# A change to a kernel

A Trainium2 kernel in raw Bass. Each change is traced through the code before it is run; then its result is given, and at the end why.

## The inputs

From the reference program:

~~~python
kernel_name = 'mk_macaron_d1_jaxref_r8_9c7f76'
~~~

The reference program's inputs, by name, type and shape:

~~~text
L0_attn_hidden_states: float32 [16, 256, 128]
L0_attn_attention_mask: int32 [4, 512]
L0_attn_Wk: float32 [128, 128]
L0_attn_bk: float32 [128]
L0_attn_Wka: float32 [128, 128]
L0_attn_bka: float32 [128]
L0_attn_Wv: float32 [128, 128]
L0_attn_bv: float32 [128]
L0_attn_gamma: float32 [128]
L0_attn_beta: float32 [128]
L0_ffn_w1_w: float32 [512, 128]
L0_ffn_w1_s: float32 [512]
L0_ffn_w2_w: float32 [512, 128]
L0_ffn_w2_s: float32 [512]
L0_ffn_h1_w: float32 [512, 512]
L0_ffn_h1_s: float32 [512]
L0_ffn_h2_w: float32 [512, 512]
L0_ffn_h2_s: float32 [512]
L0_ffn_w3_w: float32 [128, 512]
L0_ffn_w3_s: float32 [128]
~~~

## The kernel

This version passes the check below. Parts that the changes do not touch are left out, as marked.

~~~python
from contextlib import ExitStack
import concourse.bass as bass
from concourse import mybir
P = 128
F32 = mybir.dt.float32
F32R = mybir.dt.float32r
I32 = mybir.dt.int32
U16 = mybir.dt.uint16
ALU = mybir.AluOpType
ACT = mybir.ActivationFunctionType
AX_X = mybir.AxisListType.X
TOK = 512
SUB = TOK // P
ACT_Z = 2
EPS = 1e-5
WARM_UP = 10
VEC = {"s1": (0, 4), "s2": (4, 4), "sh1": (8, 4), "sh2": (12, 4), "s3": (16, 1),
       "gamma": (17, 1), "beta": (18, 1), "bk": (19, 1), "bka": (20, 1), "bv": (21, 1)}
NVEC = 22
START = {
    "PE": (
        "",
        "t p1.0 p1.1 p1.2 p1.3 flag:sum",
    ),
    "ACT": (
        "hi:w1 hi:w2 zwait z",
        "t hi:h1.0 hi:h1.1 tanh.0 hi:h1.2 tanh.1 high1.0 tanh.2 high1.1 tanh.3 high1.2 high1.3",
    ),
    "DVE": (
        "stats aggr veps bits:w1 bits:w2 bits:h1.0 norm",
        "bits:h1.1 bits:h1.2 bits:h1.3 bits:h2.0 bits:h2.1 bits:h2.2 gate.0 up.0 gate.1 up.1 bits:h2.3 bits:w3 "
        "flag:raise gate.2 up.2 flag:copy gate.3 up.3 low1.3 stats aggr veps",
    ),
}
FIRST_STEP = {
    "PE": "p2a.0 p2a.1 p2b.0 p2b.1 p2.2 t p2.3 p1.0 p1.1 p1.2 p1.3 p3.0 p3.1 p3.2 p3.3",
    "ACT": "gelu2.0 high2.0 gelu2.1 1:zwait 1:z high2.1 t gelu2.2 high2.2 tanh.0 gelu2.3 high2.3 tanh.1 high1.0 "
           "tanh.2 high1.1 tanh.3 gelu3.0 high1.2 high3.0 gelu3.1 high1.3 high3.1 zwait gelu3.2 z high3.2 gelu3.3 "
           "high3.3",
    "DVE": "low2.0 1:norm low2.1 t low2.2 gate.0 up.0 low2.3 gate.1 up.1 low1.0 gate.2 up.2 low1.1 gate.3 up.3 "
           "stats low3.0 low1.2 aggr low1.3 veps low3.1 low3.2 norm low3.3",
}
ORDER = {
    "PE": (
        "p2.0 p2.1 t p2.2 p1.0 p1.1 p2.3 a:t p1.2 p4 p1.3 a:keys p3.0 p3.1 dt a:logits p3.2 p3.3",
        "t p2.0 p2.1 p1.0 p1.1 p4 p2.2 a:values p2.3 b:t dt p1.2 p1.3 a:dt p3.0 b:keys p3.1 p3.2 p3.3 "
# ... lines 47 to 50 left out
    "ACT": (
        "gelu2.0 t high2.0 gelu2.1 high2.1 a:zwait gelu2.2 tanh.0 a:z high2.2 tanh.1 gelu2.3 a:t tanh.2 "
        "high1.0 zwait high2.3 high1.1 z tanh.3 high1.2 p4 a:keys gelu3.0 high1.3 high3.0 gelu3.1 a:logits "
        "high3.1 gelu3.2 gelu3.3 high3.2 high3.3",
        "t b:zwait gelu2.0 gelu2.1 b:z high2.0 tanh.0 high2.1 gelu2.2 p4 tanh.1 high2.2 gelu2.3 high1.0 b:t "
        "high1.1 high2.3 tanh.2 tanh.3 b:keys gelu3.0 high1.2 gelu3.1 high3.0 high3.1 high1.3 gelu3.2 "
        "high3.2 zwait gelu3.3 high3.3 b:logits z",
        "gelu2.0 p4 high2.0 gelu2.1 t high2.1 tanh.0 gelu2.2 high2.2 tanh.1 gelu2.3 high1.0 high2.3 high1.1 "
        "tanh.2 gelu3.0 high3.0 tanh.3 gelu3.1 high3.1 high1.2 gelu3.2 high3.2 high1.3 gelu3.3 zwait "
        "high3.3 z",
        "gelu2.0 t gelu2.1 high2.0 high2.1 tanh.0 gelu2.2 high2.2 gelu2.3 high2.3 tanh.1 tanh.2 high1.0 "
        "gelu3.0 zwait high1.1 p4 high3.0 gelu3.1 tanh.3 high1.2 high3.1 gelu3.2 high1.3 high3.2 gelu3.3 z "
        "high3.3",
    ),
# ... lines 65 to 78 left out
POOL_FIRST = 3
AHEAD = {"stats": 2, "aggr": 2, "veps": 2, "norm": 2, "zwait": 2, "z": 2, "t": 1, "p1": 1, "tanh": 1, "gate": 1,
         "up": 1, "high1": 1, "low1": 1, "p4": -1, "dt": -1}
def macaron_block(nc, x, w1t, w2t, h1t, h2t, w3t, wkt, wkat, wvt, vecs, out, seq):
    D = wkt.shape[0]
    ntok = x.shape[1] // D * P
    HID = w1t.shape[1]
    MC = HID // P
    NT = ntok // TOK
    NB = ntok // P
    SCALE = float(D) ** -0.5
    assert D == P and TOK % seq == 0
    with ExitStack() as ctx:
        def sb(name, shape, dt=F32):
            return ctx.enter_context(nc.sbuf_tensor(name, shape, dt))
        def bank(name):
            return ctx.enter_context(nc.psum_tensor(name, [P, TOK], F32))
        def sem(name):
            return ctx.enter_context(nc.semaphore(name))
        x_sb = sb("x_sb", [P, 2 * NB * D])
        vec = sb("vec", [P, NVEC])
        names = {"w1": (1, HID), "w2": (1, HID), "h1": (MC, HID), "h2": (MC, HID), "w3": (MC, D)}
        raw = {n: sb(f"raw_{n}", [P, k * m]) for n, (k, m) in names.items()}
# ... lines 102 to 106 left out
        ones = sb("ones", [P, seq])
        half = sb("half", [P, SUB])
        s1_half = sb("s1_half", [P, MC])
        s12_half = sb("s12_half", [P, MC])
        s3_half = sb("s3_half", [P, 1])
        bka_s = sb("bka_s", [P, 1])
        parts = [(n, k) for n in ("w1", "w2", "h1", "h2", "w3") for k in range(MC if n[0] == "h" else 1)]
        bits = sb("bits", [P, len(parts)])
        inexact = sb("inexact", [P, 1])
        flag_i = sb("flag_i", [P, 1], I32)
        stats = sb("stats", [P, SUB, 6])
        mv = sb("mv", [P, SUB, 2])
        veps = sb("veps", [P, SUB])
        fence = sb("fence", [P, 1])
# ... lines 121 to 125 left out
        xn_first = sb("xn_first", [P, TOK])
        xn_hi = sb("xn_hi", [P, TOK], F32R)
        xn_lo = sb("xn_lo", [P, TOK], F32R)
        tanh_b = [sb(f"tanh_{i}", [P, TOK]) for i in range(2)]
        gate_b = [sb(f"gate_{i}", [P, TOK]) for i in range(2)]
        full1 = [sb(f"full1_{i}", [P, TOK]) for i in range(2)]
# ... lines 132 to 144 left out
        gate_ps = [bank(f"gate_ps{i}") for i in range(2)]
        up_ps = [bank(f"up_ps{i}") for i in range(2)]
        hid_ps = [bank(f"hid_ps{i}") for i in range(2)]
        y_ps = bank("y_ps")
        xt_ps = bank("xt_ps")
        s_x0, s_x1t, s_xr, s_vec, s_w1, s_w2, s_w3, s_watt, s_out = (
            sem(n) for n in ("s_x0", "s_x1t", "s_xr", "s_vec", "s_w1", "s_w2", "s_w3", "s_watt", "s_out"))
        s_h1 = [sem(f"s_h1_{k}") for k in range(MC)]
        s_h2 = [sem(f"s_h2_{k}") for k in range(MC)]
        s_const = sem("s_const")
        s_small = sem("s_small")
        s_whi = {n: sem(f"s_whi_{n}") for n in names}
        s_bits = sem("s_bits")
        s_inexact = sem("s_inexact")
        s_bn, s_mv, s_ve, s_pow, s_z, s_t = (sem(n) for n in ("s_bn", "s_mv", "s_ve", "s_pow", "s_z", "s_t"))
        s_nmr, s_za = sem("s_nmr"), sem("s_za")
        s_xhi, s_xlo = sem("s_xhi"), sem("s_xlo")
        s_fps = sem("s_fps")
        s_flag = sem("s_flag")
        s_p1, s_tanh, s_gate, s_full1 = (sem(n) for n in ("s_p1", "s_tanh", "s_gate", "s_full1"))
# ... lines 165 to 169 left out
        s_ht, s_key, s_keysb, s_att, s_kw, s_val = (
            sem(n) for n in ("s_ht", "s_key", "s_keysb", "s_att", "s_kw", "s_val"))
        s_cs, s_rc, s_wg, s_wgk, s_pool, s_adelta, s_at, s_x2 = (
            sem(n) for n in ("s_cs", "s_rc", "s_wg", "s_wgk", "s_pool", "s_adelta", "s_at", "s_x2"))
        def loaded(n, k):
            return {"w1": s_w1, "w2": s_w2, "w3": s_w3, "h1": s_h1[k], "h2": s_h2[k]}[n]
        def part(of, n, k):
            return of[n][:, k * HID:(k + 1) * HID]
        def col(name, m=0):
            return vec[:, VEC[name][0] + m:VEC[name][0] + m + 1]
        def wblk(parts, name, k, m):
            n = names[name][1]
            return parts[name][:, k * n + m * P:k * n + (m + 1) * P]
        def xblk(t, j):
            return x_sb[:, bass.ds(t * TOK + j * P, P)]
        block = ctx.enter_context(nc.Block())
        @block.sync
        def _(eng):
            def xload(t0, t1, s):
                eng.dma_start(x_sb[:, t0 * TOK:t1 * TOK], x[:, t0 * TOK:t1 * TOK]).then_inc(s, 16)
            xload(0, 1, s_x0)
            for k in range(MC):
                eng.dma_start(raw["h1"][:, k * HID:(k + 1) * HID], h1t[:, k * HID:(k + 1) * HID]).then_inc(s_h1[k], 16)
            xload(1, 2, s_x1t)
            eng.wait_ge(s_h2[MC - 1], 16)
            eng.wait_ge(s_w3, 16)
            xload(2, NT, s_xr)
            for dst, src in ((wk, wkt), (wka, wkat), (wv, wvt)):
                eng.dma_start(dst[:, :], src).then_inc(s_watt, 16)
            with eng.Fori(0, NT) as t:
                eng.wait_ge(s_x1, t + (NT + 1))
                eng.dma_start(out[:, bass.ds(t * TOK, TOK)],
                              x_sb[:, bass.ds(t * TOK + NT * TOK, TOK)]).then_inc(s_out, 16)
            eng.wait_ge(s_out, 16 * NT)
        @block.gpsimd
        def _(eng):
            for s in (s_adelta, s_x2, s_wgk, s_za, s_xlo):
                eng.sem_inc(s, 1)
            eng.memset(ident[:, :], 0.0).then_inc(s_const, 1)
            eng.memset(ones[:, :], 1.0).then_inc(s_const, 1)
            eng.memset(half[:, :], -0.5).then_inc(s_const, 1)
            eng.wait_ge(s_const, 3)
            eng.affine_select(out=ident[:, :], in_=ident[:, :], compare_op=ALU.not_equal, fill=1.0,
                              base=0, pattern=[[-1, P]], channel_multiplier=1).then_inc(s_const, 1)
            def norm(n):
                eng.wait_ge(s_ve, n + 1)
                eng.wait_ge(s_za, n + 1)
                eng.tensor_tensor(rstd[:, :], veps[:, :], half[:, :], ALU.pow).then_inc(s_pow, 1)
                eng.wait_ge(s_pow, n + 1)
                eng.tensor_tensor(nmr[:, :], neg_mean[:, :], rstd[:, :], ALU.mult).then_inc(s_nmr, 1)
            def hi(n, k):
                eng.wait_ge(loaded(n, k), 16)
                eng.tensor_copy(part(whi, n, k), part(raw, n, k)).then_inc(s_whi[n], 1)
            def low1(m):
                eng.wait_ge(s_hi[1], m + 1)
                eng.tensor_tensor(act_lo[1][:, m, :], full1[m % 2][:, :], act_hi[1][:, m, :].bitcast(F32),
                                  ALU.subtract).then_inc(s_lo[1], 1)
            norm(0)
            hi("h1", 3)
            hi("h2", 0)
            for m in range(POOL_FIRST):
                low1(m)
                hi("h2", m + 1)
            norm(1)
            hi("w3", 0)
            with eng.Fori(2, 3 * NT) as n:
                norm(n)
        GROUP, ATT = 3, 2
        FIRST = 2
        LOOPS = NT // ATT
        assert FIRST + GROUP * LOOPS + 2 == 2 * NT
        def schedule(engine, emit, start):
            def step(i, order, L):
                for item in order.split():
                    which, _, stage = item.rpartition(":")
                    stage, _, chunk = stage.partition(".")
                    chunk = int(chunk) if chunk else None
                    if which in ("hi", "bits", "flag"):
                        emit(which, chunk, stage, L)
                    elif which.isdigit():
                        emit(stage, chunk, int(which), L)
                    elif which and L is not None:
                        emit("att_" + stage, chunk, ATT * L + "ab".index(which), L)
                    elif not which:
                        t = i + AHEAD.get(stage, 0)
                        if not isinstance(t, int) or 0 <= t < 2 * NT:
                            emit(stage, chunk, t, L)
            eng, orders = {"PE": nc.tensor, "ACT": nc.scalar, "DVE": nc.vector}[engine], ORDER[engine]
            if start:
                step(-2, START[engine][0], None)
                step(-1, START[engine][1], None)
                return
            step(0, FIRST_STEP[engine], None)
            for i in range(1, FIRST):
                step(i, orders[GROUP], None)
            with eng.Fori(0, LOOPS) as L:
                for s in range(GROUP):
                    step(GROUP * L + (FIRST + s), orders[s], L)
            for i in range(2 * NT - 2, 2 * NT + 1):
                step(i, orders[GROUP], None)
        class Uses:
            def __init__(self, start, per_loop):
                self.n, self.per_loop, self.loop_base = start, per_loop, None
            def peek(self, L):
                if L is not None and self.loop_base is None:
                    self.loop_base = self.n
                if L is None and self.loop_base is not None:
                    assert self.n == self.loop_base + self.per_loop
                    self.n, self.loop_base = self.n + (LOOPS - 1) * self.per_loop, None
                return self.n if L is None else L * self.per_loop + self.n
            def next(self, L):
                n = self.peek(L)
                self.n += 1
                return n
        @block.tensor
        def _(eng):
            def products(ps, blocks, done, general, first=True, last=True):
                seq_ = []
                for name, k, m, hi, lo in blocks:
# ... lines 289 to 297 left out
                if done is not None:
                    mm.then_inc(done, 1)
            def layer(n, T, k, wait):
                c = MC * T + k + 1
                return ((act_hi[n][:, k, :], (s_hi[n], c) if wait else None),
                        (act_lo[n][:, k, :], (s_lo[n], c) if wait else None))
            def transpose4(dst, src, done):
                for j in range(SUB):
                    mm = eng.transpose(dst[:, j * P:(j + 1) * P], src[:, j * P:(j + 1) * P], ident[:, :])
                mm.then_inc(done, 1)
            def p1(T, m, general):
                c = MC * T + m
                if isinstance(T, int) and T == 1 and m == 0:
                    eng.wait_ge(s_whi["w1"], 1)
                    eng.wait_ge(s_whi["w2"], 1)
                eng.wait_ge(s_full1, c - 1)
                hi, lo = (xn_hi[:, :], (s_xhi, T + 1)), (xn_lo[:, :], (s_xlo, T + 1))
                if m > 0:
                    hi, lo = (hi[0], None), (lo[0], None)
                products(gate_ps[m % 2][:, :], [("w1", 0, m, hi, lo)], None, general)
                products(up_ps[m % 2][:, :], [("w2", 0, m, (hi[0], None), (lo[0], None))], s_p1, general)
            def p1_first(m):
                if m == 0:
                    eng.wait_ge(s_w1, 16)
                    eng.wait_ge(s_w2, 16)
                    eng.wait_ge(s_xhi, 1)
                if m >= 2:
                    eng.wait_ge(s_full1, m - 1)
                eng.matmul(gate_ps[m % 2][:, :], wblk(raw, "w1", 0, m), xn_first[:, :], start=True, stop=True)
                eng.matmul(up_ps[m % 2][:, :], wblk(raw, "w2", 0, m), xn_first[:, :], start=True,
                           stop=True).then_inc(s_p1, 1)
            def p23(n, T, m, general, ks=range(MC)):
                prev, w = (1, "h1") if n == 2 else (2, "h2")
                first, last = ks[0] == 0, ks[-1] == MC - 1
                if isinstance(T, int) and T == 0 and m == 0 and first:
                    eng.wait_ge(s_whi[w], MC)
                if not first:
                    pass
                elif n == 2 and m < 2:
                    if not (isinstance(T, int) and T == 0):
                        eng.wait_ge(s_gelu[3], MC * T - MC + m + 3)
                elif n == 3 and m < 2:
                    eng.wait_ge(s_gelu[2], MC * T + m + 3)
                else:
                    eng.wait_ge(s_gelu[n], MC * T + m - 1)
                products(hid_ps[m % 2][:, :], [(w, k, m, *layer(prev, T, k, wait=(m == 0))) for k in ks],
                         s_p[n] if last else None, general, first, last)
            def flag_sum():
                eng.wait_ge(s_inexact, 1)
                eng.matmul(y_ps[0:1, 0:1], inexact[:, 0:1], ones[:, 0:1], start=True, stop=True).then_inc(s_fps, 1)
            def stages(general, transposed, xt_reader):
                norms = Uses(transposed, GROUP + ATT)
                last = {"xt": xt_reader, "y": [(s_flag, 1)], "inside": False}
                def free(bank, reader):
                    for s, n in last[bank]:
                        eng.wait_ge(s, n)
                    last[bank] = [reader]
                def emit(stage, chunk, t, L):
                    if L is not None and not last["inside"]:
                        last.update(xt=[(s_xlo, GROUP * L + FIRST), (s_adelta, ATT * L + 1)],
                                    y=[(s_x1, GROUP * L + (FIRST - 1)), (s_x2, ATT * L + 1)], inside=True)
                    if L is None and last["inside"]:
                        last.update(xt=[(s_xlo, 2 * NT - 1), (s_adelta, NT + 1)],
                                    y=[(s_x1, 2 * NT - 3), (s_x2, NT + 1)], inside=False)
                    if stage == "flag":
                        flag_sum()
                    elif stage == "p1" and isinstance(t, int) and t == 0:
                        p1_first(chunk)
                    elif stage == "p1":
                        p1(t, chunk, general)
                    elif stage in ("p2a", "p2b"):
                        p23(2, t, chunk, general, range(0, 2) if stage == "p2a" else range(2, MC))
                    elif stage in ("p2", "p3"):
                        p23(int(stage[1]), t, chunk, general)
                    elif stage in ("t", "att_t"):
                        n = norms.next(L)
                        eng.wait_ge(s_z, n + 1)
                        eng.wait_ge(s_za, n + 2)
                        free("xt", (s_xlo if stage == "t" else s_ht, t + 1))
                        transpose4(xt_ps, z, s_t)
                    elif stage == "p4":
                        if isinstance(t, int) and t == 0:
                            eng.wait_ge(s_whi["w3"], 1)
                        free("y", (s_delta, t + 1))
                        products(y_ps[:, :], [("w3", k, 0, *layer(3, t, k, wait=True)) for k in range(MC)],
                                 s_p4, general)
                    elif stage == "dt":
                        free("y", (s_x1, t + 1))
                        transpose4(y_ps, delta, s_dt)
                    elif stage == "att_keys":
                        free("xt", (s_keysb, t + 1))
                        eng.wait_ge(s_watt, 48)
                        eng.matmul(xt_ps[:, :], wk[:, :], h_t[:, :], start=True, stop=True).then_inc(s_key, 1)
                    elif stage == "att_logits":
                        free("xt", (s_kw, t + 1))
                        eng.matmul(xt_ps[:, :], wka[:, :], keys[:, :], start=True, stop=True).then_inc(s_att, 1)
                    elif stage == "att_values":
                        free("xt", (s_adelta, t + 2))
                        eng.matmul(xt_ps[:, :], wv[:, :], h_t[:, :], start=True, stop=True).then_inc(s_val, 1)
                    elif stage == "att_dt":
                        eng.wait_ge(s_adelta, t + 2)
                        free("y", (s_x2, t + 2))
                        transpose4(y_ps, adelta, s_at)
                return emit
# ... lines 402 to 405 left out
            with eng.register("flag") as flag:
                eng.wait_ge(s_flag, 1)
                eng.reg_load(flag, flag_i[0:1, 0:1])
                with eng.If_eq(flag, 0):
                    schedule("PE", stages(False, 1, [(s_xhi, 1)]), False)
                with eng.Else():
                    schedule("PE", stages(True, 1, [(s_xhi, 1)]), False)
        @block.scalar
        def _(eng):
            eng.dma_start(vec[:, :], vecs).then_inc(s_vec, 16)
            eng.dma_start(raw["w1"][:, :], w1t).then_inc(s_w1, 16)
            eng.dma_start(raw["w2"][:, :], w2t).then_inc(s_w2, 16)
            for k in range(MC):
                eng.dma_start(raw["h2"][:, k * HID:(k + 1) * HID], h2t[:, k * HID:(k + 1) * HID]).then_inc(s_h2[k], 16)
            eng.dma_start(raw["w3"][:, :], w3t).then_inc(s_w3, 16)
            eng.wait_ge(s_const, 3)
            eng.activation(primed[:, :], half[:, 0:1], ACT.Gelu)
            def hi(n, k):
                eng.wait_ge(loaded(n, k), 16)
                eng.activation(part(whi, n, k), part(raw, n, k), ACT.Copy).then_inc(s_whi[n], 1)
            def tanh(T, m):
                c = MC * T + m
                if isinstance(T, int) and c == 0:
                    eng.wait_ge(s_small, 4)
                eng.wait_ge(s_p1, c + 1)
                if not (isinstance(T, int) and c < 2):
                    eng.wait_ge(s_gate, c - 1)
                eng.activation(tanh_b[m % 2][:, :], gate_ps[m % 2][:, :], ACT.Tanh,
                               scale=s1_half[:, m:m + 1]).then_inc(s_tanh, 1)
            def high1(T, m):
                eng.wait_ge(s_full1, MC * T + m + 1)
                eng.activation(act_hi[1][:, m, :], full1[m % 2][:, :], ACT.Copy).then_inc(s_hi[1], 1)
            def gelu(n, T, m):
                eng.wait_ge(s_p[n], MC * T + m + 1)
                if n == 2 and m < 2:
                    if not (isinstance(T, int) and T == 0):
                        eng.wait_ge(s_lo[3], MC * T - MC + m + 3)
                elif n == 3 and m < 2:
                    eng.wait_ge(s_lo[2], MC * T + m + 3)
                else:
                    eng.wait_ge(s_lo[n], MC * T + m - 1)
                eng.activation(full23[m % 2][:, :], hid_ps[m % 2][:, :], ACT.Gelu,
                               scale=col("sh1" if n == 2 else "sh2", m)).then_inc(s_gelu[n], 1)
            def high23(n, T, m):
                eng.wait_ge(s_gelu[n], MC * T + m + 1)
                eng.activation(act_hi[n][:, m, :], full23[m % 2][:, :], ACT.Copy).then_inc(s_hi[n], 1)
            def z_blocks(t):
                for j in range(ACT_Z):
                    zz = eng.activation(z[:, j * P:(j + 1) * P], xblk(t, j), ACT.Identity, bias=nmr[:, j:j + 1],
                                        scale=rstd[:, j:j + 1])
                zz.then_inc(s_za, 1)
            norms, z_norms = Uses(0, GROUP + ATT), Uses(0, GROUP + ATT)
            def emit(stage, chunk, t, L):
                if stage == "hi":
                    hi(t, chunk or 0)
                elif stage == "tanh":
                    tanh(t, chunk)
                elif stage == "high1":
                    high1(t, chunk)
                elif stage in ("zwait", "att_zwait"):
                    n = z_norms.next(L)
                    eng.wait_ge(s_nmr, n + 1)
                    if not isinstance(n, int) or n > 0:
                        eng.wait_ge(s_t, n)
                elif stage in ("z", "att_z"):
                    z_blocks(t)
                elif stage in ("gelu2", "gelu3"):
                    gelu(int(stage[-1]), t, chunk)
                elif stage in ("high2", "high3"):
                    high23(int(stage[-1]), t, chunk)
                elif stage == "p4":
                    eng.wait_ge(s_p4, t + 1)
                    eng.activation(delta[:, :], y_ps[:, :], ACT.Copy, scale=s3_half[:, 0:1]).then_inc(s_delta, 1)
                elif stage == "t":
                    eng.wait_ge(s_t, norms.next(L) + 1)
                    to = xn_first if isinstance(t, int) and t == 0 else xn_hi
                    eng.activation(to[:, :], xt_ps[:, :], ACT.Copy).then_inc(s_xhi, 1)
                elif stage == "att_t":
                    eng.wait_ge(s_t, norms.next(L) + 1)
                    eng.activation(h_t[:, :], xt_ps[:, :], ACT.Identity, bias=col("beta"),
                                   scale=col("gamma")).then_inc(s_ht, 1)
                elif stage == "att_keys":
                    eng.wait_ge(s_key, t + 1)
                    eng.wait_ge(s_wgk, t + 1)
                    eng.activation(keys[:, :], xt_ps[:, :], ACT.Identity, bias=col("bk")).then_inc(s_keysb, 1)
                elif stage == "att_logits":
                    eng.wait_ge(s_att, t + 1)
                    eng.activation(kw[:, :], xt_ps[:, :], ACT.Exp, bias=bka_s[:, 0:1],
                                   scale=SCALE).then_inc(s_kw, 1)
            schedule("ACT", emit, True)
            schedule("ACT", emit, False)
        @block.vector
        def _(eng):
            eng.wait_ge(s_vec, 16)
            eng.tensor_scalar(s1_half[:, :], vec[:, 0:MC], 0.5, None, ALU.mult).then_inc(s_small, 1)
            eng.tensor_scalar(s3_half[:, :], col("s3"), 0.5, None, ALU.mult).then_inc(s_small, 1)
            eng.tensor_scalar(bka_s[:, :], col("bka"), SCALE, None, ALU.mult).then_inc(s_small, 1)
            eng.wait_ge(s_small, 3)
            eng.tensor_tensor(s12_half[:, :], s1_half[:, :], vec[:, 4:4 + MC], ALU.mult).then_inc(s_small, 1)
            def or_bits(n, k):
                eng.wait_ge(loaded(n, k), 16)
                q = parts.index((n, k))
                low_halves = part(raw, n, k).bitcast(U16).rearrange("p (c two) -> p c two", two=2)[:, :, 0]
                eng.tensor_reduce(bits[:, q:q + 1], low_halves, AX_X, ALU.max).then_inc(s_bits, 1)
            def raise_flag():
                eng.wait_ge(s_bits, len(parts))
                eng.tensor_reduce(inexact[:, :], bits[:, :], AX_X, ALU.max).then_inc(s_inexact, 1)
            def copy_flag():
                eng.wait_ge(s_fps, 1)
                eng.tensor_copy(flag_i[0:1, :], y_ps[0:1, 0:1]).then_inc(s_flag, 1)
            def norm_stats(t):
                for j in range(SUB):
                    eng.bn_stats(stats[:, j, :], xblk(t, j)).then_inc(s_bn, 1)
            def norm_aggr(n):
                eng.wait_ge(s_bn, SUB * n + SUB)
                eng.memset(fence[:, :], 0.0)
                for j in range(SUB):
                    eng.bn_aggr(mv[:, j, :], stats[:, j, :]).then_inc(s_mv, 1)
            def norm_veps(n, a, b):
                eng.wait_ge(s_mv, SUB * n + SUB)
                eng.tensor_scalar(neg_mean[:, :], mv[:, :, 0], -1.0, None, ALU.mult)
                eng.tensor_scalar(veps[:, :], mv[:, :, 1], a, b, ALU.mult, ALU.add).then_inc(s_ve, 1)
            def norm_apply(n, t):
                eng.wait_ge(s_nmr, n + 1)
                if not isinstance(n, int) or n > 0:
                    eng.wait_ge(s_t, n)
                for j in range(ACT_Z, SUB):
                    zz = eng.tensor_scalar(z[:, j * P:(j + 1) * P], xblk(t, j), mv[:, j, 0:1], rstd[:, j:j + 1],
                                           ALU.subtract, ALU.mult)
                zz.then_inc(s_z, 1)
            def gate(T, m):
                c = MC * T + m
                eng.wait_ge(s_tanh, c + 1)
                if not (isinstance(T, int) and c < 2):
                    eng.wait_ge(s_full1, c - 1)
                eng.scalar_tensor_tensor(gate_b[m % 2][:, :], tanh_b[m % 2][:, :], 1.0, gate_ps[m % 2][:, :],
                                         ALU.add, ALU.mult).then_inc(s_gate, 1)
            def up(T, m):
                c = MC * T + m
                eng.wait_ge(s_gate, c + 1)
                if not (isinstance(T, int) and c < 2):
                    eng.wait_ge(s_lo[1], c - 1)
                eng.scalar_tensor_tensor(full1[m % 2][:, :], up_ps[m % 2][:, :], s12_half[:, m:m + 1],
                                         gate_b[m % 2][:, :], ALU.mult, ALU.mult).then_inc(s_full1, 1)
            def low(n, T, m):
                eng.wait_ge(s_hi[n], MC * T + m + 1)
                if n == 1 and isinstance(T, int) and T == 0:
                    eng.wait_ge(s_lo[1], POOL_FIRST)
                full = full1 if n == 1 else full23
                eng.tensor_tensor(act_lo[n][:, m, :], full[m % 2][:, :], act_hi[n][:, m, :].bitcast(F32),
                                  ALU.subtract).then_inc(s_lo[n], 1)
            def batches():
                return [slice(b * seq, (b + 1) * seq) for b in range(TOK // seq)]
            norms = {stage: Uses(0, GROUP + ATT) for stage in ("aggr", "veps", "norm")}
            x2_adds = Uses(0, ATT)
            def emit(stage, chunk, t, L):
                if stage == "bits":
                    or_bits(t, chunk or 0)
                elif stage == "flag":
                    (raise_flag if t == "raise" else copy_flag)()
                elif stage == "stats":
                    if L is None and t == 0:
                        eng.wait_ge(s_x0, 16)
                    elif L is None and t == 1:
                        eng.wait_ge(s_x1t, 16)
                    elif L is None and t == 2:
                        eng.wait_ge(s_xr, 16)
                    elif L is not None:
                        eng.wait_ge(s_x2, x2_adds.peek(L) + 1)
                    elif t >= NT:
                        eng.wait_ge(s_x2, NT + 1)
                    norm_stats(t)
                elif stage == "att_stats":
# ... lines 579 to 583 left out
                    norm_veps(norms["veps"].next(L), 1.0, EPS)
                elif stage == "att_veps":
                    norm_veps(norms["veps"].next(L), 1.0 + EPS, EPS * EPS)
                elif stage in ("norm", "att_norm"):
                    norm_apply(norms["norm"].next(L), t)
                elif stage == "t":
                    eng.wait_ge(s_xhi, t + 1)
                    eng.tensor_tensor(xn_lo[:, :], xt_ps[:, :], xn_hi[:, :].bitcast(F32),
                                      ALU.subtract).then_inc(s_xlo, 1)
                elif stage == "gate":
                    gate(t, chunk)
# ... lines 595 to 598 left out
                elif stage == "dt":
                    eng.wait_ge(s_dt, t + 1)
                    xt = x_sb[:, bass.ds(t * TOK, TOK)]
                    eng.tensor_tensor(xt, xt, y_ps[:, :], ALU.add).then_inc(s_x1, 1)
                elif stage == "att_cumsum":
                    eng.wait_ge(s_kw, t + 1)
# ... lines 605 to 611 left out
                elif stage == "att_weight":
                    eng.wait_ge(s_rc, (t + 1) * (TOK // seq))
                    eng.tensor_tensor(wgt[:, :], kw[:, :], rcsum[:, :], ALU.mult).then_inc(s_wg, 1)
                elif stage == "att_weight_keys":
                    eng.wait_ge(s_wg, t + 1)
                    eng.tensor_tensor(wgt_keys[:, :], wgt[:, :], keys[:, :], ALU.mult).then_inc(s_wgk, 1)
                elif stage == "att_pool":
                    eng.wait_ge(s_wgk, t + 2)
                    for b in batches():
                        pl = eng.tensor_tensor_scan(pooled[:, b], ones[:, :], wgt_keys[:, b], 0.0,
                                                    ALU.mult, ALU.add)
                    pl.then_inc(s_pool, 1)
                elif stage == "att_values":
                    eng.wait_ge(s_pool, t + 1)
                    eng.wait_ge(s_x2, t + 1)
                    eng.wait_ge(s_val, t + 1)
                    eng.scalar_tensor_tensor(adelta[:, :], xt_ps[:, :], col("bv"), pooled[:, :],
                                             ALU.add, ALU.mult).then_inc(s_adelta, 1)
                elif stage == "att_dt":
                    x2_adds.next(L)
                    eng.wait_ge(s_at, t + 1)
                    eng.tensor_tensor(x_sb[:, bass.ds(t * TOK + NT * TOK, TOK)], x_sb[:, bass.ds(t * TOK, TOK)],
                                      y_ps[:, :], ALU.add).then_inc(s_x2, 1)
            schedule("DVE", emit, True)
            schedule("DVE", emit, False)
def kernel(**inputs):
# ... lines 638 to 641 left out
    def get(n):
        return _np.asarray(inputs[n])
    X = get("L0_attn_hidden_states")
    nb, seq, D = X.shape
    def blocks(a):
        return _np.ascontiguousarray(a.reshape(-1, P, a.shape[1]).transpose(1, 0, 2).reshape(P, -1))
    arrays = {"x": blocks(X.reshape(nb * seq, D))}
    for n, src in (("w1t", "L0_ffn_w1_w"), ("w2t", "L0_ffn_w2_w"), ("h1t", "L0_ffn_h1_w"), ("h2t", "L0_ffn_h2_w"),
                   ("w3t", "L0_ffn_w3_w"), ("wkt", "L0_attn_Wk"), ("wkat", "L0_attn_Wka"), ("wvt", "L0_attn_Wv")):
# ... lines 651 to 655 left out
    args = [nc.dram_tensor(n, a.shape, _mybir.dt.from_np(a.dtype), kind="ExternalInput").ap()
            for n, a in arrays.items()]
    out = nc.dram_tensor("out", arrays["x"].shape, F32, kind="ExternalOutput").ap()
# ... lines 659 to 662 left out
~~~

## The check

Each version is built for the chip and then run in the instruction-level simulator with its race detector on. The run must end, and the outputs must be finite and agree with the reference within bounds. A version can fail by a data race, a semaphore race, a deadlock, NaN or inf, wrong values, a read of memory that it has not written, or a refusal by the build. The simulator fills memory that was never written with NaN and refuses most reads of bytes that still belong to an earlier tile.

## Change 1, to the kernel above

~~~diff
--- before.py
+++ after.py
@@ -23,22 +23,22 @@
         "t p1.0 p1.1 p1.2 p1.3 flag:sum",
     ),
     "ACT": (
-        "hi:w1 hi:w2 zwait z",
-        "t hi:h1.0 hi:h1.1 tanh.0 hi:h1.2 tanh.1 high1.0 tanh.2 high1.1 tanh.3 high1.2 high1.3",
+        "zwait z",
+        "t hi:h1.0 hi:h1.1 tanh.0 bits:h2.0 tanh.1 high1.0 bits:h2.1 tanh.2 high1.1 bits:w3 tanh.3 high1.2 high1.3",
     ),
     "DVE": (
-        "stats aggr veps bits:w1 bits:w2 bits:h1.0 norm",
-        "bits:h1.1 bits:h1.2 bits:h1.3 bits:h2.0 bits:h2.1 bits:h2.2 gate.0 up.0 gate.1 up.1 bits:h2.3 bits:w3 "
-        "flag:raise gate.2 up.2 flag:copy gate.3 up.3 low1.3 stats aggr veps",
+        "stats aggr veps scales bits:w1 norm",
+        "bits:w2 t bits:h1.0 bits:h1.1 bits:h1.2 gate.0 bits:h1.3 up.0 gate.1 up.1 bits:h2.2 bits:h2.3 "
+        "flag:raise gate.2 flag:copy up.2 gate.3 up.3 low1.3 stats aggr veps",
     ),
 }
 FIRST_STEP = {
-    "PE": "p2a.0 p2a.1 p2b.0 p2b.1 p2.2 t p2.3 p1.0 p1.1 p1.2 p1.3 p3.0 p3.1 p3.2 p3.3",
-    "ACT": "gelu2.0 high2.0 gelu2.1 1:zwait 1:z high2.1 t gelu2.2 high2.2 tanh.0 gelu2.3 high2.3 tanh.1 high1.0 "
-           "tanh.2 high1.1 tanh.3 gelu3.0 high1.2 high3.0 gelu3.1 high1.3 high3.1 zwait gelu3.2 z high3.2 gelu3.3 "
+    "PE": "p2a.0 p2a.1 p2b.0 p2b.1 p2.2 p2.3 t p1.0 p1.1 p3.0 p1.2 p3.1 p1.3 p3.2 p3.3",
+    "ACT": "gelu2.0 high2.0 gelu2.1 high2.1 1:zwait 1:z gelu2.2 high2.2 t gelu2.3 tanh.0 high2.3 tanh.1 high1.0 "
+           "gelu3.0 high1.1 tanh.2 high3.0 gelu3.1 tanh.3 high1.2 high3.1 high1.3 zwait gelu3.2 z high3.2 gelu3.3 "
            "high3.3",
-    "DVE": "low2.0 1:norm low2.1 t low2.2 gate.0 up.0 low2.3 gate.1 up.1 low1.0 gate.2 up.2 low1.1 gate.3 up.3 "
-           "stats low3.0 low1.2 aggr low1.3 veps low3.1 low3.2 norm low3.3",
+    "DVE": "low2.0 1:norm low2.1 low2.2 t low2.3 gate.0 up.0 gate.1 up.1 low1.0 low1.1 gate.2 up.2 low3.0 gate.3 "
+           "up.3 stats low1.2 low3.1 aggr low1.3 veps low3.2 norm low3.3",
 }
 ORDER = {
     "PE": (
@@ -112,6 +112,7 @@
         bka_s = sb("bka_s", [P, 1])
         parts = [(n, k) for n in ("w1", "w2", "h1", "h2", "w3") for k in range(MC if n[0] == "h" else 1)]
         bits = sb("bits", [P, len(parts)])
+        seen = sb("seen", [P, HID])
         inexact = sb("inexact", [P, 1])
         flag_i = sb("flag_i", [P, 1], I32)
         stats = sb("stats", [P, SUB, 6])
@@ -171,6 +172,8 @@
             sem(n) for n in ("s_ht", "s_key", "s_keysb", "s_att", "s_kw", "s_val"))
         s_cs, s_rc, s_wg, s_wgk, s_pool, s_adelta, s_at, s_x2 = (
             sem(n) for n in ("s_cs", "s_rc", "s_wg", "s_wgk", "s_pool", "s_adelta", "s_at", "s_x2"))
+        def act_z(t):
+            return 1 if isinstance(t, int) and t == 0 else ACT_Z
         def loaded(n, k):
             return {"w1": s_w1, "w2": s_w2, "w3": s_w3, "h1": s_h1[k], "h2": s_h2[k]}[n]
         def part(of, n, k):
@@ -182,15 +185,25 @@
             return parts[name][:, k * n + m * P:k * n + (m + 1) * P]
         def xblk(t, j):
             return x_sb[:, bass.ds(t * TOK + j * P, P)]
+        def gate_home(T, m):
+            return y_ps if isinstance(T, int) and (T, m) == (0, 2) else gate_ps[m % 2]
+        def up_home(T, m):
+            return hid_ps[1] if isinstance(T, int) and (T, m) == (0, 2) else up_ps[m % 2]
+        def low_halves(n, k):
+            return part(raw, n, k).bitcast(U16).rearrange("p (c two) -> p c two", two=2)[:, :, 0]
         block = ctx.enter_context(nc.Block())
         @block.sync
         def _(eng):
             def xload(t0, t1, s):
                 eng.dma_start(x_sb[:, t0 * TOK:t1 * TOK], x[:, t0 * TOK:t1 * TOK]).then_inc(s, 16)
             xload(0, 1, s_x0)
+            eng.dma_start(raw["w2"][:, :], w2t).then_inc(s_w2, 16)
+            for k in (0, 2):
+                eng.dma_start(part(raw, "h1", k), h1t[:, k * HID:(k + 1) * HID]).then_inc(s_h1[k], 16)
+            xload(1, 2, s_x1t)
             for k in range(MC):
-                eng.dma_start(raw["h1"][:, k * HID:(k + 1) * HID], h1t[:, k * HID:(k + 1) * HID]).then_inc(s_h1[k], 16)
-            xload(1, 2, s_x1t)
+                eng.dma_start(part(raw, "h2", k), h2t[:, k * HID:(k + 1) * HID]).then_inc(s_h2[k], 16)
+            eng.dma_start(raw["w3"][:, :], w3t).then_inc(s_w3, 16)
             eng.wait_ge(s_h2[MC - 1], 16)
             eng.wait_ge(s_w3, 16)
             xload(2, NT, s_xr)
@@ -203,7 +216,7 @@
             eng.wait_ge(s_out, 16 * NT)
         @block.gpsimd
         def _(eng):
-            for s in (s_adelta, s_x2, s_wgk, s_za, s_xlo):
+            for s in (s_adelta, s_x2, s_wgk, s_za):
                 eng.sem_inc(s, 1)
             eng.memset(ident[:, :], 0.0).then_inc(s_const, 1)
             eng.memset(ones[:, :], 1.0).then_inc(s_const, 1)
@@ -225,7 +238,10 @@
                 eng.tensor_tensor(act_lo[1][:, m, :], full1[m % 2][:, :], act_hi[1][:, m, :].bitcast(F32),
                                   ALU.subtract).then_inc(s_lo[1], 1)
             norm(0)
+            hi("h1", 2)
             hi("h1", 3)
+            hi("w1", 0)
+            hi("w2", 0)
             hi("h2", 0)
             for m in range(POOL_FIRST):
                 low1(m)
@@ -310,7 +326,10 @@
                 if isinstance(T, int) and T == 1 and m == 0:
                     eng.wait_ge(s_whi["w1"], 1)
                     eng.wait_ge(s_whi["w2"], 1)
-                eng.wait_ge(s_full1, c - 1)
+                if isinstance(T, int) and (T, m) == (1, 0):
+                    eng.wait_ge(s_full1, 1)
+                else:
+                    eng.wait_ge(s_full1, c - 1)
                 hi, lo = (xn_hi[:, :], (s_xhi, T + 1)), (xn_lo[:, :], (s_xlo, T + 1))
                 if m > 0:
                     hi, lo = (hi[0], None), (lo[0], None)
@@ -321,16 +340,19 @@
                     eng.wait_ge(s_w1, 16)
                     eng.wait_ge(s_w2, 16)
                     eng.wait_ge(s_xhi, 1)
-                if m >= 2:
-                    eng.wait_ge(s_full1, m - 1)
-                eng.matmul(gate_ps[m % 2][:, :], wblk(raw, "w1", 0, m), xn_first[:, :], start=True, stop=True)
-                eng.matmul(up_ps[m % 2][:, :], wblk(raw, "w2", 0, m), xn_first[:, :], start=True,
+                    eng.wait_ge(s_xlo, 1)
+                if m == 3:
+                    eng.wait_ge(s_full1, 2)
+                eng.matmul(gate_home(0, m)[:, :], wblk(raw, "w1", 0, m), xn_first[:, :], start=True, stop=True)
+                eng.matmul(up_home(0, m)[:, :], wblk(raw, "w2", 0, m), xn_first[:, :], start=True,
                            stop=True).then_inc(s_p1, 1)
             def p23(n, T, m, general, ks=range(MC)):
                 prev, w = (1, "h1") if n == 2 else (2, "h2")
                 first, last = ks[0] == 0, ks[-1] == MC - 1
                 if isinstance(T, int) and T == 0 and m == 0 and first:
                     eng.wait_ge(s_whi[w], MC)
+                if isinstance(T, int) and (n, T, m) == (2, 0, 1) and first:
+                    eng.wait_ge(s_full1, 3)
                 if not first:
                     pass
                 elif n == 2 and m < 2:
@@ -344,10 +366,10 @@
                          s_p[n] if last else None, general, first, last)
             def flag_sum():
                 eng.wait_ge(s_inexact, 1)
-                eng.matmul(y_ps[0:1, 0:1], inexact[:, 0:1], ones[:, 0:1], start=True, stop=True).then_inc(s_fps, 1)
+                eng.matmul(hid_ps[0][0:1, 0:1], inexact[:, 0:1], ones[:, 0:1], start=True, stop=True).then_inc(s_fps, 1)
             def stages(general, transposed, xt_reader):
                 norms = Uses(transposed, GROUP + ATT)
-                last = {"xt": xt_reader, "y": [(s_flag, 1)], "inside": False}
+                last = {"xt": xt_reader, "y": [(s_gate, 3)], "inside": False}
                 def free(bank, reader):
                     for s, n in last[bank]:
                         eng.wait_ge(s, n)
@@ -407,17 +429,15 @@
                 eng.wait_ge(s_flag, 1)
                 eng.reg_load(flag, flag_i[0:1, 0:1])
                 with eng.If_eq(flag, 0):
-                    schedule("PE", stages(False, 1, [(s_xhi, 1)]), False)
+                    schedule("PE", stages(False, 1, [(s_xhi, 1), (s_xlo, 1)]), False)
                 with eng.Else():
-                    schedule("PE", stages(True, 1, [(s_xhi, 1)]), False)
+                    schedule("PE", stages(True, 1, [(s_xhi, 1), (s_xlo, 1)]), False)
         @block.scalar
         def _(eng):
+            eng.dma_start(raw["w1"][:, :], w1t).then_inc(s_w1, 16)
             eng.dma_start(vec[:, :], vecs).then_inc(s_vec, 16)
-            eng.dma_start(raw["w1"][:, :], w1t).then_inc(s_w1, 16)
-            eng.dma_start(raw["w2"][:, :], w2t).then_inc(s_w2, 16)
-            for k in range(MC):
-                eng.dma_start(raw["h2"][:, k * HID:(k + 1) * HID], h2t[:, k * HID:(k + 1) * HID]).then_inc(s_h2[k], 16)
-            eng.dma_start(raw["w3"][:, :], w3t).then_inc(s_w3, 16)
+            for k in (1, 3):
+                eng.dma_start(part(raw, "h1", k), h1t[:, k * HID:(k + 1) * HID]).then_inc(s_h1[k], 16)
             eng.wait_ge(s_const, 3)
             eng.activation(primed[:, :], half[:, 0:1], ACT.Gelu)
             def hi(n, k):
@@ -430,7 +450,7 @@
                 eng.wait_ge(s_p1, c + 1)
                 if not (isinstance(T, int) and c < 2):
                     eng.wait_ge(s_gate, c - 1)
-                eng.activation(tanh_b[m % 2][:, :], gate_ps[m % 2][:, :], ACT.Tanh,
+                eng.activation(tanh_b[m % 2][:, :], gate_home(T, m)[:, :], ACT.Tanh,
                                scale=s1_half[:, m:m + 1]).then_inc(s_tanh, 1)
             def high1(T, m):
                 eng.wait_ge(s_full1, MC * T + m + 1)
@@ -449,8 +469,12 @@
             def high23(n, T, m):
                 eng.wait_ge(s_gelu[n], MC * T + m + 1)
                 eng.activation(act_hi[n][:, m, :], full23[m % 2][:, :], ACT.Copy).then_inc(s_hi[n], 1)
+            def or_bits(n, k):
+                eng.wait_ge(loaded(n, k), 16)
+                q = parts.index((n, k))
+                eng.activation(seen[:, :], low_halves(n, k), ACT.Copy, accum_out=bits[:, q:q + 1]).then_inc(s_bits, 1)
             def z_blocks(t):
-                for j in range(ACT_Z):
+                for j in range(act_z(t)):
                     zz = eng.activation(z[:, j * P:(j + 1) * P], xblk(t, j), ACT.Identity, bias=nmr[:, j:j + 1],
                                         scale=rstd[:, j:j + 1])
                 zz.then_inc(s_za, 1)
@@ -458,6 +482,8 @@
             def emit(stage, chunk, t, L):
                 if stage == "hi":
                     hi(t, chunk or 0)
+                elif stage == "bits":
+                    or_bits(t, chunk or 0)
                 elif stage == "tanh":
                     tanh(t, chunk)
                 elif stage == "high1":
@@ -478,8 +504,10 @@
                     eng.activation(delta[:, :], y_ps[:, :], ACT.Copy, scale=s3_half[:, 0:1]).then_inc(s_delta, 1)
                 elif stage == "t":
                     eng.wait_ge(s_t, norms.next(L) + 1)
-                    to = xn_first if isinstance(t, int) and t == 0 else xn_hi
-                    eng.activation(to[:, :], xt_ps[:, :], ACT.Copy).then_inc(s_xhi, 1)
+                    if isinstance(t, int) and t == 0:
+                        eng.activation(xn_first[:, 0:TOK // 2], xt_ps[:, 0:TOK // 2], ACT.Copy).then_inc(s_xhi, 1)
+                    else:
+                        eng.activation(xn_hi[:, :], xt_ps[:, :], ACT.Copy).then_inc(s_xhi, 1)
                 elif stage == "att_t":
                     eng.wait_ge(s_t, norms.next(L) + 1)
                     eng.activation(h_t[:, :], xt_ps[:, :], ACT.Identity, bias=col("beta"),
@@ -496,23 +524,23 @@
             schedule("ACT", emit, False)
         @block.vector
         def _(eng):
-            eng.wait_ge(s_vec, 16)
-            eng.tensor_scalar(s1_half[:, :], vec[:, 0:MC], 0.5, None, ALU.mult).then_inc(s_small, 1)
-            eng.tensor_scalar(s3_half[:, :], col("s3"), 0.5, None, ALU.mult).then_inc(s_small, 1)
-            eng.tensor_scalar(bka_s[:, :], col("bka"), SCALE, None, ALU.mult).then_inc(s_small, 1)
-            eng.wait_ge(s_small, 3)
-            eng.tensor_tensor(s12_half[:, :], s1_half[:, :], vec[:, 4:4 + MC], ALU.mult).then_inc(s_small, 1)
+            def scales():
+                eng.wait_ge(s_vec, 16)
+                eng.tensor_scalar(s1_half[:, :], vec[:, 0:MC], 0.5, None, ALU.mult).then_inc(s_small, 1)
+                eng.tensor_scalar(s3_half[:, :], col("s3"), 0.5, None, ALU.mult).then_inc(s_small, 1)
+                eng.tensor_scalar(bka_s[:, :], col("bka"), SCALE, None, ALU.mult).then_inc(s_small, 1)
+                eng.wait_ge(s_small, 3)
+                eng.tensor_tensor(s12_half[:, :], s1_half[:, :], vec[:, 4:4 + MC], ALU.mult).then_inc(s_small, 1)
             def or_bits(n, k):
                 eng.wait_ge(loaded(n, k), 16)
                 q = parts.index((n, k))
-                low_halves = part(raw, n, k).bitcast(U16).rearrange("p (c two) -> p c two", two=2)[:, :, 0]
-                eng.tensor_reduce(bits[:, q:q + 1], low_halves, AX_X, ALU.max).then_inc(s_bits, 1)
+                eng.tensor_reduce(bits[:, q:q + 1], low_halves(n, k), AX_X, ALU.max).then_inc(s_bits, 1)
             def raise_flag():
                 eng.wait_ge(s_bits, len(parts))
                 eng.tensor_reduce(inexact[:, :], bits[:, :], AX_X, ALU.max).then_inc(s_inexact, 1)
             def copy_flag():
                 eng.wait_ge(s_fps, 1)
-                eng.tensor_copy(flag_i[0:1, :], y_ps[0:1, 0:1]).then_inc(s_flag, 1)
+                eng.tensor_copy(flag_i[0:1, :], hid_ps[0][0:1, 0:1]).then_inc(s_flag, 1)
             def norm_stats(t):
                 for j in range(SUB):
                     eng.bn_stats(stats[:, j, :], xblk(t, j)).then_inc(s_bn, 1)
@@ -526,10 +554,12 @@
                 eng.tensor_scalar(neg_mean[:, :], mv[:, :, 0], -1.0, None, ALU.mult)
                 eng.tensor_scalar(veps[:, :], mv[:, :, 1], a, b, ALU.mult, ALU.add).then_inc(s_ve, 1)
             def norm_apply(n, t):
-                eng.wait_ge(s_nmr, n + 1)
-                if not isinstance(n, int) or n > 0:
+                if isinstance(n, int) and n == 0:
+                    eng.wait_ge(s_pow, 1)
+                else:
+                    eng.wait_ge(s_nmr, n + 1)
                     eng.wait_ge(s_t, n)
-                for j in range(ACT_Z, SUB):
+                for j in range(act_z(t), SUB):
                     zz = eng.tensor_scalar(z[:, j * P:(j + 1) * P], xblk(t, j), mv[:, j, 0:1], rstd[:, j:j + 1],
                                            ALU.subtract, ALU.mult)
                 zz.then_inc(s_z, 1)
@@ -538,14 +568,14 @@
                 eng.wait_ge(s_tanh, c + 1)
                 if not (isinstance(T, int) and c < 2):
                     eng.wait_ge(s_full1, c - 1)
-                eng.scalar_tensor_tensor(gate_b[m % 2][:, :], tanh_b[m % 2][:, :], 1.0, gate_ps[m % 2][:, :],
+                eng.scalar_tensor_tensor(gate_b[m % 2][:, :], tanh_b[m % 2][:, :], 1.0, gate_home(T, m)[:, :],
                                          ALU.add, ALU.mult).then_inc(s_gate, 1)
             def up(T, m):
                 c = MC * T + m
                 eng.wait_ge(s_gate, c + 1)
                 if not (isinstance(T, int) and c < 2):
                     eng.wait_ge(s_lo[1], c - 1)
-                eng.scalar_tensor_tensor(full1[m % 2][:, :], up_ps[m % 2][:, :], s12_half[:, m:m + 1],
+                eng.scalar_tensor_tensor(full1[m % 2][:, :], up_home(T, m)[:, :], s12_half[:, m:m + 1],
                                          gate_b[m % 2][:, :], ALU.mult, ALU.mult).then_inc(s_full1, 1)
             def low(n, T, m):
                 eng.wait_ge(s_hi[n], MC * T + m + 1)
@@ -563,6 +593,8 @@
                     or_bits(t, chunk or 0)
                 elif stage == "flag":
                     (raise_flag if t == "raise" else copy_flag)()
+                elif stage == "scales":
+                    scales()
                 elif stage == "stats":
                     if L is None and t == 0:
                         eng.wait_ge(s_x0, 16)
@@ -586,6 +618,9 @@
                     norm_veps(norms["veps"].next(L), 1.0 + EPS, EPS * EPS)
                 elif stage in ("norm", "att_norm"):
                     norm_apply(norms["norm"].next(L), t)
+                elif stage == "t" and isinstance(t, int) and t == 0:
+                    eng.wait_ge(s_t, 1)
+                    eng.tensor_copy(xn_first[:, TOK // 2:], xt_ps[:, TOK // 2:]).then_inc(s_xlo, 1)
                 elif stage == "t":
                     eng.wait_ge(s_xhi, t + 1)
                     eng.tensor_tensor(xn_lo[:, :], xt_ps[:, :], xn_hi[:, :].bitcast(F32),
~~~

### Trace

1. The hunks in order.
- START: ACT loses `hi:w1 hi:w2 hi:h1.2` and gains `bits:h2.0 bits:h2.1 bits:w3`. DVE gains a `scales` item and a `t`, and its bits are reordered.
- FIRST_STEP: the three lists are reordered.
- `seen` [P, HID] is added in SBUF.
- `act_z`, `gate_home`, `up_home` and a shared `low_halves` are added. Chunk (0, 2) moves to `y_ps` and `hid_ps[1]`.
- Loads move between the sync and scalar queues.
- gpsimd no longer raises `s_xlo` at the start, and it takes `hi` for h1.2, w1 and w2.
- PE: `p1` at (1, 0), `p1_first`, `p23`, `flag_sum` (now in `hid_ps[0]`), and the readers of `y` and `xt`.
- ACT: `or_bits` with `accum_out`, `act_z`, and half of the first `xn_first` copy.
- DVE: the scale constants are wrapped in `scales()`, `norm_apply` waits on `s_pow` for n = 0, and a tile-0 `t` branch is added.

2. Semaphore totals for the moved weight work. `parts` has 1+1+4+4+1 = 11 entries when MC = 4. DVE does w1, w2, h1.0 to h1.3, h2.2 and h2.3, which is 8; ACT does h2.0, h2.1 and w3, which is 3. `eng.wait_ge(s_bits, len(parts))` needs all 11, so no mixture of the two engines meets it early. For `s_whi["h1"]`, ACT gives two and gpsimd two, against `wait_ge(s_whi[w], MC)`. w1 and w2 get one each from gpsimd. The counts agree.

3. Loads. Each of `s_w1`, `s_w2`, `s_w3`, `s_vec`, `s_h1[k]` and `s_h2[k]` is raised once by 16: h1.0 and h1.2 come on sync, h1.1 and h1.3 on scalar, and all h2 on sync before its waits. No load is lost.

4. PSUM homes of the first tile. `p1_first` writes m = 0 to pair 0, m = 1 to pair 1, m = 2 to `y_ps` and `hid_ps[1]`, and m = 3 to pair 1 after `wait_ge(s_full1, 2)`. Does T = 1, m = 0 overwrite pair 0 too soon? Its last reader is chunk 0, and `wait_ge(s_full1, 1)` covers that. At T = 1, m = 1, c = 5 and the wait is 4, which is chunk 3. The first later `y_ps` write waits for `(s_gate, 3)`, which is gate(0, 2). `hid_ps[1]` is held by `wait_ge(s_full1, 3)`. `hid_ps[0]` holds the flag until `s_flag`, which PE awaits before its branch. All are covered.

5. `s_xlo` loses its starting 1. The new DVE branch raises it once at t = 0; T = 1 then gives 2, which matches `(s_xlo, T + 1)`. PE waits for both `s_xhi` and `s_xlo` before it uses `xn_first`, so both halves are written.

6. DVE's norm 0 now waits only for `s_pow`. Can veps(1) overwrite `neg_mean` while gpsimd still multiplies it? DVE's later `t` has `eng.wait_ge(s_t, 1)`. The transposes behind it wait for `s_za` at 2, and ACT raised that after `s_nmr` reached 1. That chain closes the question.

7. The split of `xt_ps`. ACT reads columns 0:256 after `s_t` reaches 1, and DVE reads 256: after the same value. The old DVE branch waited for `s_xhi`; the new one does not. Both halves lie in one 2 KiB bank over all quadrants. The Trainium skill (PSUM) states that a ScalarE read and a VectorE read of one bank × quadrant collide, even at disjoint columns. So a possible bank conflict is open here, if the two reads overlap in time. Whether a read against a read is reported by the check is not printed.

8. Is `scales` really issued? The code was unconditional at the head of the vector block. Now it is a function reached only from `elif stage == "scales": scales()` in `emit`. The item stands in the first DVE START string, run by `step(-2, START[engine][0], None)`. By hand: `"scales".rpartition(":")` gives which = "" and stage = "scales"; chunk is None. It is not hi, bits or flag; "" is not a digit; the `elif which and` arm is false. The arm `elif not which` sets `t = i + AHEAD.get(stage, 0)`.

9. `AHEAD` lists stats, aggr, veps, norm, zwait, z, t, p1, tanh, gate, up, high1, low1, p4 and dt. There is no "scales" entry and no hunk touches that table or `schedule`. So t = -2 + 0 = -2. The guard `if not isinstance(t, int) or 0 <= t < 2 * NT` is false, and `emit` is not called. By contrast `stats` in the same string has t = -2 + 2 = 0 and passes. No other list contains `scales`, so `scales()` is never called.

10. Consequence. Only `scales` raises `s_small` in the printed code (four increments), and it alone writes `s1_half`, `s12_half`, `s3_half` and `bka_s`. ACT's second START string reaches `tanh.0` with T = -1 + 1 = 0 and c = 0, so `eng.wait_ge(s_small, 4)` is issued with the count at 0. ACT stops there.

11. The others follow. DVE reaches `gate.0` and waits for `s_tanh` at 1. PE's `p1.3` waits for `s_full1` at 2. gpsimd's low1(0) waits for `s_hi[1]` at 1, which ACT raises only after the blocked tanh. ACT's bits for h2.0 also come after it, so `s_bits` stays short of 11 and the flag is never raised. Nothing left can raise `s_small`. The unwritten scales are not read, because tanh is stopped before its read.

12. Remaining places. The ACT sum of low halves is non-negative, so it is nonzero exactly when some half is nonzero. `seen` is written only by ACT, and nothing printed reads it. PE lines 402 to 405 are left out, but they belong to the tensor block and the verdict does not need them.

13. Weighing. The unissued `scales` stops ACT on every schedule, within the first tile. The shared read of `xt_ps` comes slightly earlier in time but is only possible, and both its accesses are reads. The forecast is a hang: ACT waiting for `s_small` at 4, with DVE, PE and gpsimd queued behind it.

Verdict before the run: it deadlocks (chance of passing: 3 in 100).

### Result

The version failed with a data race.

~~~text
PsumBankConflict: PSUM bank conflict (core 0): Activation READ(xt_ps) and the earlier DVE READ(xt_ps) both use PSUM bank 7, partitions 0-31, and nothing orders them: the earlier instruction is DVE instruction #17 and engine Activation is only synchronized with DVE instructions through #15.
Prior Instruction I-3054 : DVE TensorCopy wait:S[s_t]>=1 out=[dt.float32@xn_first_set+256:[[512, 128], [1, 256]]] in=[dt.float32@xt_ps_set+256:[[512, 128], [1, 256]]]  update:S[s_xlo]++1
[cut]
~~~

## Trying a fix

Step 7 found the reported fault: DVE's TensorCopy #17 and ACT's copy both follow only `s_t`, in bank 7. Steps 8 to 11 found another, and the number 17 confirms it: 11 statistics instructions, one reduction, three norm blocks, one reduction, then the copy leave no room for `scales`.

~~~diff
--- before.py
+++ after.py
@@ -28,5 +28,5 @@
     ),
     "DVE": (
-        "stats aggr veps scales bits:w1 norm",
+        "stats aggr veps 0:scales bits:w1 norm",
         "bits:w2 t bits:h1.0 bits:h1.1 bits:h1.2 gate.0 bits:h1.3 up.0 gate.1 up.1 bits:h2.2 bits:h2.3 "
         "flag:raise gate.2 flag:copy up.2 gate.3 up.3 low1.3 stats aggr veps",
@@ -620,5 +620,5 @@
                     norm_apply(norms["norm"].next(L), t)
                 elif stage == "t" and isinstance(t, int) and t == 0:
-                    eng.wait_ge(s_t, 1)
+                    eng.wait_ge(s_xhi, 1)
                     eng.tensor_copy(xn_first[:, TOK // 2:], xt_ps[:, TOK // 2:]).then_inc(s_xlo, 1)
                 elif stage == "t":
~~~

`s_xhi` at 1 means ACT has finished its half, so the two reads of `xt_ps` are ordered; it also carries the order behind `s_t` and `s_nmr`. The prefix in `0:scales` takes the digit arm and issues the constants, giving `s_small` its four counts. No semaphore total changes. ACT's copy needs nothing that DVE does later, so no cycle arises. The remaining risk lies in the new uint16 accumulation on ACT and the left-out PE start lines. Chance of passing: 86 in 100.

The patched version failed with a data race.

~~~text
RaceCondition: Single-core race (core 0)
WRITE(seen) without proper synchronization with prior op WRITE(seen) which is Activation instruction #11, but this WRITE is only synchronized with Activation instructions through #10.
Prior Instruction I-2391 : ACT Activation wait:S[s_h2_0]>=16 out=[dt.float32@seen_set:[[512, 128], [1, 512]], dt.float32@bits_set+6:[[11, 128], [1, 1]]] in=[dt.uint16@raw_h2_set:[[4096, 128], [2, 512]], 0, 1, 0] func=ActivationFunctionType.Copy  update:S[s_bits]++1
Current Instruction I-2397 : ACT Activation wait:S[s_h2_1]>=16 out=[dt.float32@seen_set:[[512, 128], [1, 512]], dt.float32@bits_set+7:[[11, 128], [1, 1]]] in=[dt.uint16@raw_h2_set+1024:[[4096, 128], [2, 512]], 0, 1, 0] func=ActivationFunctionType.Copy  update:S[s_bits]++1
~~~

### A second try, on top of the first

The first try's two faults are gone: ACT passed its `s_small` wait, and a third fault, hidden until now, shows. Both records are ACT accumulations from the new `or_bits`: h2.0 is instruction #11, h2.1 is the current one, and both fill `seen`. Between them ACT issues `tanh.1` and `high1.0`, whose wait for `s_full1` at 1 leads back through gate.0 only to tanh.0, #10. Queue order does not count as completion. `bits:w3` rewrites `seen` a third time. Each later write needs its predecessor's completion. Counts 1 and 2 of `s_bits` cannot supply it, because DVE's eight increments mix with ACT's three. A semaphore for ACT's sums can: counts 1 and 2 release the second and third writes. `raise_flag` must then wait for 8 and 3. Three copies of `seen` would spend SBUF instead.

~~~diff
--- before.py
+++ after.py
@@ -157,4 +157,6 @@
         s_whi = {n: sem(f"s_whi_{n}") for n in names}
         s_bits = sem("s_bits")
+        s_seen = sem("s_seen")
+        act_parts = [("h2", 0), ("h2", 1), ("w3", 0)]
         s_inexact = sem("s_inexact")
         s_bn, s_mv, s_ve, s_pow, s_z, s_t = (sem(n) for n in ("s_bn", "s_mv", "s_ve", "s_pow", "s_z", "s_t"))
@@ -473,5 +475,8 @@
                 eng.wait_ge(loaded(n, k), 16)
                 q = parts.index((n, k))
-                eng.activation(seen[:, :], low_halves(n, k), ACT.Copy, accum_out=bits[:, q:q + 1]).then_inc(s_bits, 1)
+                before = act_parts.index((n, k))
+                if before > 0:
+                    eng.wait_ge(s_seen, before)
+                eng.activation(seen[:, :], low_halves(n, k), ACT.Copy, accum_out=bits[:, q:q + 1]).then_inc(s_seen, 1)
             def z_blocks(t):
                 for j in range(act_z(t)):
@@ -537,5 +542,6 @@
                 eng.tensor_reduce(bits[:, q:q + 1], low_halves(n, k), AX_X, ALU.max).then_inc(s_bits, 1)
             def raise_flag():
-                eng.wait_ge(s_bits, len(parts))
+                eng.wait_ge(s_bits, len(parts) - len(act_parts))
+                eng.wait_ge(s_seen, len(act_parts))
                 eng.tensor_reduce(inexact[:, :], bits[:, :], AX_X, ALU.max).then_inc(s_inexact, 1)
             def copy_flag():
~~~

ACT issues h2.0, h2.1 and w3 in the order of `act_parts`, so each waits only for increments already issued before it, and no cycle can form. DVE still waits for all eleven columns: eight counted by `s_bits`, three by `s_seen`. One semaphore is added and no SBUF. The PSUM homes and reused buffers, walked again, have their waits. What remains is a value surprise in the accumulated sums, or a fault in left-out lines. Chance of passing: 86 in 100.

The patched version passed the check.

The last run passes all the patches together. The version was not run on a chip. For `xt_ps` the patch cures the fault and gives up the overlap of the two half copies. `s_seen` orders the three writes of `seen`, though no printed line reads that buffer: the order meets the check's demand, and no value in the printed code depends on which write lands last. The first try's sentence "No semaphore total changes" leaves out `s_small`, whose total goes from 0 to 4. No run tested `0:scales` alone, and none hung without it; the second message shows that ACT got past `tanh.0`, and so past its wait for `s_small`. No further place to mend shows.

## Why change 1 failed

The Trainium skill (PSUM) decides the first fault: ScalarE and VectorE reads of one bank × quadrant collide, reads against reads and disjoint columns included. The check asks for an order, whatever the timing. Before the change, the `t` stage made no DVE read of `xt_ps` for tile 0; for later tiles it waits for `eng.wait_ge(s_xhi, t + 1)` first. On a chip, overlapping reads would raise the collision error and mostly return wrong data.

The second fault has another rule: a list item reaches `emit` only through an arm of `step` that accepts it. Before the change the constants stood at the head of the vector block, outside any list.

The third rule is the one that the second run shows: the check wants a ScalarE write over bytes that ScalarE wrote earlier to be ordered after the earlier write's completion, by a wait, a chain of waits or an explicit drain, and queue order alone does not give that. Before the change ACT had no `or_bits` and there was no `seen`; DVE's reductions each wrote their own column of `bits` and nothing else.

The trace in hindsight. Step 7 found the pair and the rule, then left it open: "Whether a read against a read is reported by the check is not printed." The page it cited counts reads against reads as a bank collision, so the unordered pair was a fault to forecast. Step 13 then called it "only possible, and both its accesses are reads", assuming that the two must overlap in time. The missing order was certain from the two waits on `s_t`, and the `t` item precedes `gate.0` in DVE's second START string and `tanh.0` in ACT's, so it is met before the wait on `s_small`. The forecast of a hang therefore named the wrong first failure.

Steps 8 to 11 are sound: the guard drops `scales`, so a hang would follow, though no run shows it. The patched version issues the item through the digit arm.

Step 12 passed over the third fault. "`seen` is written only by ACT, and nothing printed reads it" is true, but it settles nothing about three writes of the same bytes, for which the waits between them had to be traced.

To carry over. When a copy out of one PSUM bank × quadrant is split between ScalarE and VectorE, look for an order between the two reads, by a wait of one on the other or by a chain of waits, not only for a shared wait on the producer. Disjoint columns or two reads do not excuse the pair, and a missing order counts as certain even if overlap in time is not. For the check, a ScalarE scratch output that nobody reads still needs its repeated writes ordered.
